# A change to a kernel

A Trainium2 kernel in raw Bass for eight cores. Each change is traced through the code before it is run; then its result is given, and at the end why.

## The inputs

From the reference program:

~~~python
kernel_name = 'mk_xattn_ffn_d2_seqx_r8_8f30dc'
~~~

The reference program's inputs, by name, type and shape, before any split over the cores:

~~~text
x: float32 [8, 128, 512]
ctx_4096: float32 [8, 128, 512]
mask_Bx1x4096_ff1: float32 [8, 1, 512]
mask_1x1xSxS2_ff0: float32 [1, 1, 128, 128]
L0_xattn_Wq: float32 [64, 128]
L0_xattn_bq: float32 [64]
L0_xattn_Wk: float32 [64, 128]
L0_xattn_bk: float32 [64]
L0_xattn_Wv: float32 [64, 128]
L0_xattn_bv: float32 [64]
L0_xattn_Wo: float32 [128, 64]
L0_xattn_bo: float32 [128]
L0_ffn_w_gate: float32 [1376, 512]
L0_ffn_w_up: float32 [1376, 512]
L0_ffn_w_down: float32 [512, 1376]
L1_xattn_Wq: float32 [4096, 512]
L1_xattn_Wk: float32 [1024, 512]
L1_xattn_Wv: float32 [1024, 512]
L1_xattn_Wo: float32 [512, 4096]
L1_xattn_q_norm_w: float32 [128]
L1_xattn_k_norm_w: float32 [128]
L1_ffn_w12: float32 [1024, 512]
L1_ffn_b12: float32 [1024]
L1_ffn_w3: float32 [512, 512]
L1_ffn_b3: float32 [512]
~~~

## The kernel

This version passes the check below. Parts that the changes do not touch are left out, as marked.

~~~python
from contextlib import ExitStack
import concourse.bass as bass
from concourse import mybir
F32 = mybir.dt.float32
FR = mybir.dt.float32r
ACT = mybir.ActivationFunctionType
ALU = mybir.AluOpType
AX_X = mybir.AxisListType.X
CORES = 8
P = 128
D = 512
KC = D // P
EPS = 1e-5
H0, DH0 = 8, 8
E0 = H0 * DH0
STACK = 32
NPATCH = D // P
MASKED = -1e30
LARGEST = 3e38
KVH, GROUP, HD = 8, 4, 128
INTER = 1376
NBLK = -(-INTER // D)
LASTW = INTER - (NBLK - 1) * D
STREAM = (["k0", "k1", "g0", "u0", "g1", "u1", "d0", "g2", "u2", "d1", "d2", "v0", "q0", "q1", "q2", "q3", "v1"]
          + [n for g in range(4, KVH) for n in (f"q{g}", f"o{g - 4}")]
          + [f"o{g}" for g in range(KVH - 4, KVH)] + ["G", "U", "D"])
AT = {name: i for i, name in enumerate(STREAM)}
WHOLE = ("k0", "k1", "v0", "v1")
WIDTH = {"g2": LASTW, "u2": LASTW}
PARTS = {"d2": -(-LASTW // P)}
STAGES, SPLITS = 10, 4
UNSPLIT = WHOLE + ("g0", "u0", "q0", "q1", "D")
FULL_OUT = (2, 3)
SPLIT = [n for n in STREAM if n not in UNSPLIT]
SPLIT_AT = {name: i for i, name in enumerate(SPLIT)}
SPLIT_PARTS = {name: (2, KC) if name == "G" else
               (0, 2) if name[0] == "o" and int(name[1]) not in FULL_OUT else
               (0, PARTS.get(name, KC)) for name in SPLIT}
UNITS = [(name, a, min(a + 2, SPLIT_PARTS[name][1])) for name in SPLIT for a in range(*SPLIT_PARTS[name], 2)]
def is_split(name, p):
    first, end = SPLIT_PARTS.get(name, (0, 0))
    return first <= p < end
def done_count(name, part=None):
    return max(i + 1 for i, (n, a, b) in enumerate(UNITS) if n == name and (part is None or a <= part < b))
def used(name):
    return AT[name] + 1
def turned_parts(n):
    return n + 1 + (n >= NBLK - 1)
DOWN = ["d0", "d1", "d2"]
GATE = ["g0", "g1", "g2"]
UP = ["u0", "u1", "u2"]
HALF = D // 2
BIAS_STEPS = (3, 4, 5)
STEPS = KVH + 3
MADE_TO = (("q3", 0), ("q4", 2), ("q5", 2), ("q6", 2), ("q7", 2), ("o4", 0), ("o5", 0), ("o6", 0), ("o7", 0), ("U", 0),
           ("U", 2))
def whole_outs(g):
    return sum(n not in FULL_OUT for n in range(g + 1))
def units_ahead(s):
    return done_count(*MADE_TO[s]) - (done_count(*MADE_TO[s - 1]) if s else done_count("q2"))
FILL = 13
def wait(eng, sem, value):
    if value > 0:
        eng.wait_ge(sem, value)
def build(nc, A, out):
    with ExitStack() as ctx:
        def alloc(stack):
            return lambda name, shape, dt=F32: stack.enter_context(nc.sbuf_tensor(name, shape, dt))
        ps = ctx.enter_context(nc.psum_tensor("ps", [P, 8, 512], F32))
        g_ = alloc(ctx)
        with nc.sbuf_tensor("stage", [P, STAGES, KC, D], F32) as stage:
            pass
        w_lo = g_("w_lo", [P, STAGES, KC, D], FR)
        w_hi = g_("w_hi", [P, SPLITS, KC, D], FR)
        x = g_("x", [P, D])
        xn = g_("xn", [P, D])
        hT = g_("hT", [P, KC, P])
        hT_hi = g_("hT_hi", [P, KC, P], FR)
        hT_lo = g_("hT_lo", [P, KC, P], FR)
        ctxT = g_("ctxT", [P, KC, P])
        ident = g_("ident", [P, P])
        neghalf = g_("neghalf", [P, KVH])
        stats = g_("stats", [P, 2, 6])
        sums = g_("sums", [P, 4])
# ... lines 85 to 98 left out
        ones = g_("ones", [1, P])
        ones_r = g_("ones_r", [1, P], FR)
        with ExitStack() as l0:
            a_ = alloc(l0)
# ... lines 103 to 120 left out
            o_raw = a_("o_raw", [P, 2, 4, P])
            rden0 = a_("rden0", [P, 2, 4 * GROUP])
            o_tile = a_("o_tile", [P, NPATCH, E0])
            gel = a_("gel", [P, 2, P])
# ... lines 125 to 129 left out
        with ExitStack() as l1:
# ... lines 131 to 134 left out
            with nc.sbuf_tensor("bias_in", [1, 3 * D], F32) as bias_in:
                pass
            bias_lo = a_("bias_lo", [1, 3 * D], FR)
            bias_hi = a_("bias_hi", [1, 3 * D], FR)
            silu = a_("silu", [P, 2, D])
            gated = a_("gated", [P, 2, D])
            gT = a_("gT", [P, KC, P])
            gT_hi = a_("gT_hi", [P, 2, KC, P], FR)
            gT_lo = a_("gT_lo", [P, 2, KC, P], FR)
            q_sq = a_("q_sq", [P, GROUP, HD])
            q_norm = a_("q_norm", [P, 2, GROUP, HD])
            qT = a_("qT", [P, 2, GROUP, P])
            qsum = a_("qsum", [P, GROUP])
            qvar = a_("qvar", [P, GROUP])
            rq = a_("rq", [P, GROUP])
            prob = a_("prob", [P, 2, GROUP, P])
            negmax = a_("negmax", [P, 2, GROUP])
            den = a_("den", [P, 2, GROUP])
            rden = a_("rden", [P, 2, GROUP])
            pT = a_("pT", [P, 2, GROUP, P])
            oT = a_("oT", [P, 2, 2, P])
            oT_hi = a_("oT_hi", [P, 2, GROUP, P], FR)
            oT_lo = a_("oT_lo", [P, 2, GROUP, P], FR)
        names = """x_in wst_in early_in ctxT_in ctx_in value_in late_in att_in out_written
            ident_zero ident_ready const_ready zeros_ready
            chunk_used
            stats_ready half_mean_ready squares_ready centered_ready mean_ready var_ready ln_rstd xn_ready ln_turned hT_ready hT_hi_ready hT_lo_ready hi_ready lo_ready q_eps_ready
            sel_zero sel_built sel_ready ones_built key_ready lo_bias_ready mask_step_ready
            mask_ready factor_ready neg_hi_ready k_stack_done q_stack_done k_stack_ready q_stack_ready q_max_ready
            v0_done v0_ready vaug_zero vaug_ready neg_zero s0_done max0_ready max_turned st0_done exp0_ready pv0_done
            o_raw_ready o_raw_turned rden0_ready o0_ready oT0_done gelu_ready wo0_done out_masked_ready half0_ready x_ready
            k_copied v_copied ksq_ready ksum_ready kvar_ready krstd_ready knorm_ready kT_done kT_copied
            silu_ready gated_ready g_turned gT_ready gT_hi_ready gT_lo_ready
            sq_ready qsum_ready qvar_ready rq_ready qnorm_ready q_turned qT_ready
            s_done masked_ready exp_ready rden_ready pn_ready p_turned pT_ready
            pv_done oT_ready oT_hi_ready oT_lo_ready oT_rest_ready
            bias_hi_ready bias_lo_ready neg_mask_ready""".split()
        S = {n: ctx.enter_context(nc.semaphore(n)) for n in names}
        k0_in = [ctx.enter_context(nc.semaphore(f"k0_in{p}")) for p in range(KC)]
        w_in = [ctx.enter_context(nc.semaphore(f"w_in{i}")) for i in range(STAGES)]
        K0_BANK, Q0_BANK, V0_BANK = 4, 6, 3
        S_BANKS = 0, 2, 4, 2
        MAX_BANKS = 0, 2
        ST_BANKS = 0, 4, 2, 0
        PV0_BANKS, TURN0_BANKS = (4, 2), (5, 3)
        KV_BANKS = 7, 6, 2, 6
        LN_BANKS = 4, 5
        GT_BANK, DOWN_BANK = 6, 7
        KT_BANKS = 4, 5
        Q_BANKS = 0, 1, 7
        G1T_BANKS = 6, 4
        QT_BANK, S_BANK, PT_BANK, OT_BANK, WO_BANK = 2, 3, 4, 5, 6
        def pair_cols(q):
            return slice(2 * P * q, 2 * P * (q + 1))
        def tiles(bank):
            return ps[:, bank:bank + 2, :].rearrange("p a (s n) -> p a s n", n=P)
        def heads(bank, n=GROUP):
            return ps[:, bank].rearrange("p (h d) -> p h d", h=n)
        def slot_of(name):
            return AT[name] % STAGES
        def chunk_in(eng, name):
            eng.wait_ge(w_in[slot_of(name)], 16 * (AT[name] // STAGES + (slot_of(name) > 0)))
        block = ctx.enter_context(nc.Block())
        @block.sync
        def _(sp):
            sp.dma_start(x[:], A["x"]).then_inc(S["x_in"], 16)
            sp.dma_start(wst[:], A["wst"]).then_inc(S["wst_in"], 16)
            sp.dma_start(ctx_nat[:], A["ctx"]).then_inc(S["ctx_in"], 16)
            sp.dma_start(wv0[:], A["wv0"]).then_inc(S["ctx_in"], 16)
            sp.dma_start(ctxT[:], A["ctxT"]).then_inc(S["ctxT_in"], 16)
            for p in range(KC):
                sp.dma_start(stage[:, 0, p], A["weights"][0, :, p]).then_inc(k0_in[p], 16)
            sp.dma_start(mask_b[:], A["mask"].partition_broadcast(P)).then_inc(S["late_in"], 16)
            sp.dma_start(wo0[:], A["wo0"]).then_inc(S["late_in"], 16)
            sp.dma_start(bo_col[:], A["bo0"]).then_inc(S["late_in"], 16)
            sp.dma_start(norm_w[:, 0:2], A["norm_w"]).then_inc(S["late_in"], 16)
            def chunk_load(c):
                name = STREAM[c]
                if c >= STAGES:
                    sp.wait_ge(S["chunk_used"], c - STAGES + 1)
                n, w = PARTS.get(name, KC), WIDTH.get(name, D)
                sp.dma_start(stage[:, slot_of(name), 0:n, :w], A["weights"][c, :, 0:n, :w])\
                  .then_inc(w_in[slot_of(name)], 16)
            for c in range(1, STAGES):
                chunk_load(c)
            for c in range(STAGES, len(STREAM)):
                if STREAM[c] == "q0":
                    sp.wait_ge(S["half0_ready"], 2)
                    sp.dma_start(mask1[:], A["mask1"]).then_inc(S["att_in"], 16)
# ... lines 224 to 229 left out
        def _(pool):
            V = nc.gpsimd
# ... lines 232 to 238 left out
            V.memset(neg_pad[:], 0.0).then_inc(S["neg_zero"], 1)
            pool.wait_ge(S["sel_zero"], 1)
            V.affine_select(out=sel_f32[:].rearrange("p (h c) -> p h c", c=STACK),
                            in_=sel_f32[:].rearrange("p (h c) -> p h c", c=STACK),
                            compare_op=ALU.not_equal, fill=1.0, base=-3 * DH0,
                            pattern=[[0, 4], [1, STACK]], channel_multiplier=-1).then_inc(S["sel_built"], 1)
            pool.wait_ge(S["ident_zero"], 1)
            V.affine_select(out=ident[:], in_=ident[:], compare_op=ALU.not_equal, fill=1.0, base=0,
                            pattern=[[-1, P]], channel_multiplier=1).then_inc(S["ident_ready"], 1)
            def ln_power(i):
                pool.wait_ge(S["var_ready"], i + 1)
                V.tensor_tensor(rstd[:], vareps[:], neghalf[:, 0:1], ALU.pow).then_inc(S["ln_rstd"], 1)
            pool.wait_ge(S["const_ready"], 2)
            pool.wait_ge(S["vaug_zero"], 1)
            V.memset(v_aug[:, :, :, DH0:DH0 + 1], 1.0).then_inc(S["vaug_ready"], 1)
            ln_power(0)
            ln_power(1)
            pool.wait_ge(S["k_copied"], 2)
            V.tensor_tensor(k_norm[:], k_raw[:], k_raw[:], ALU.mult).then_inc(S["ksq_ready"], 1)
            pool.wait_ge(S["kvar_ready"], 1)
            V.tensor_tensor(krstd[:], kvar[:], neghalf[:], ALU.pow).then_inc(S["krstd_ready"], 1)
            pool.wait_ge(S["krstd_ready"], 1)
            V.tensor_tensor(k_norm[:], k_raw[:], krstd[:].unsqueeze(2).broadcast_to([P, KVH, HD]), ALU.mult)\
             .then_inc(S["knorm_ready"], 1)
            for s in range(STEPS):
                if s < KVH:
                    pool.wait_ge(S["qvar_ready"], s + 1)
                    V.tensor_tensor(rq[:], qvar[:], neghalf[:, 0:GROUP], ALU.pow).then_inc(S["rq_ready"], 1)
                if 1 <= s <= KVH:
                    g = s - 1
                    pool.wait_ge(S["rden_ready"], g + 1)
                    V.tensor_tensor(prob[:, g % 2], prob[:, g % 2],
                                    rden[:, g % 2].unsqueeze(2).broadcast_to([P, GROUP, P]), ALU.mult)\
                     .then_inc(S["pn_ready"], 1)
                if s in BIAS_STEPS:
                    i = BIAS_STEPS.index(s)
                    cols = slice(i * D, (i + 1) * D)
                    pool.wait_ge(S["bias_hi_ready"], i + 1)
                    V.tensor_tensor(bias_lo[:, cols], bias_in[:, cols], bias_hi[:, cols].bitcast(F32), ALU.subtract)\
                     .then_inc(S["bias_lo_ready"], 1)
            ln_power(3)
        @block.scalar
        def _(act):
            def copy(o, i):
                return nc.scalar.activation(o, i, ACT.Copy)
            high_units = iter(UNITS)
            def hi(n):
                for _ in range(n):
                    name, a, b = next(high_units)
                    chunk_in(act, name)
                    if SPLIT_AT[name] >= SPLITS:
                        act.wait_ge(S["chunk_used"], used(SPLIT[SPLIT_AT[name] - SPLITS]))
                    s, w = SPLIT_AT[name] % SPLITS, WIDTH.get(name, D)
                    copy(w_hi[:, s, a:b, :w], stage[:, slot_of(name), a:b, :w]).then_inc(S["hi_ready"], 1)
            act.dma_start(mask_row[:], A["mask"]).then_inc(S["early_in"], 16)
            act.dma_start(stack_col[:], A["stack_col"]).then_inc(S["early_in"], 16)
            act.dma_start(bv0[:], A["bv0"].partition_broadcast(P)).then_inc(S["value_in"], 16)
            act.wait_ge(S["sel_built"], 1)
# ... lines 297 to 299 left out
            def stack_high(q, m):
                bank, sel = ((K0_BANK, 5), (Q0_BANK, 4))[m]
                act.wait_ge(S[("k_stack_done", "q_stack_done")[m]], q + 1)
                for g in range(2):
                    nc.scalar.activation(neg_hi[:, q, m, g], ps[:, bank + q * (m == 0), g * 2 * P:(g + 1) * 2 * P],
                                         ACT.Identity, bias=lo_bias[:, m, g:g + 1], scale=stack_col[:, sel:sel + 1])\
                      .then_inc(S["neg_hi_ready"], 1)
            def kv_copy(i):
                act.wait_ge(S["chunk_used"], used(WHOLE[i]))
                dst = (k_raw, v)[i // 2][:, 4 * (i % 2):4 * (i % 2) + 4]
                copy(dst, heads(KV_BANKS[i])).then_inc(S[("k_copied", "v_copied")[i // 2]], 1)
            def exp0(u):
                act.wait_ge(S["st0_done"], u + 1)
                nc.scalar.activation(pT0[:, u], tiles(ST_BANKS[u]), ACT.Exp, scale=float(DH0) ** -0.5)\
                  .then_inc(S["exp0_ready"], 1)
            def gelu0(q):
                act.wait_ge(S["oT0_done"], q + 1)
                nc.scalar.activation(gel[:, q], ps[:, PV0_BANKS[q], 0:P], ACT.Gelu).then_inc(S["gelu_ready"], 1)
# ... lines 318 to 327 left out
            def ln_evac(i):
                for half in range(2):
                    act.wait_ge(S["ln_turned"], 2 * i - 1 + half)
                    copy(hT[:, 2 * half:2 * half + 2], heads(LN_BANKS[half])[:, 0:2]).then_inc(S["hT_ready"], 1)
                act.wait_ge(S["hT_ready"], 2 * i)
                copy(hT_hi[:], hT[:]).then_inc(S["hT_hi_ready"], 1)
            def gate(n, bank, w=D):
                act.wait_ge(S["chunk_used"], used(GATE[n]))
                act.wait_ge(S["ln_rstd"], 2)
                wait(act, S["gated_ready"], n - 1)
                nc.scalar.activation(silu[:, n % 2, :w], ps[:, bank, :w], ACT.Silu, scale=rstd[:]).then_inc(S["silu_ready"], 1)
            def gated_evac(n, parts=KC, rows=P):
                act.wait_ge(S["g_turned"], n + 1)
                if n >= 2:
                    act.wait_ge(S["chunk_used"], used(DOWN[n - 2]))
                m = parts if rows == P else parts - 1
                last = copy(gT_hi[:, n % 2, 0:m], heads(GT_BANK)[:, 0:m])
                if rows < P:
                    last.then_inc(S["gT_hi_ready"], 1)
                    last = copy(gT_hi[:rows, n % 2, m], heads(GT_BANK)[:rows, m])
                last.then_inc(S["gT_hi_ready"], 1)
# ... lines 349 to 366 left out
            def squares(g):
                act.wait_ge(S["chunk_used"], used(f"q{g}"))
                wait(act, S["qsum_ready"], g)
                nc.scalar.activation(q_sq[:], heads(Q_BANKS[g % 3]), ACT.Square).then_inc(S["sq_ready"], 1)
            def turned_q(g):
                act.wait_ge(S["q_turned"], g + 1)
                wait(act, S["s_done"], g - 1)
                copy(qT[:, g % 2], heads(QT_BANK)).then_inc(S["qT_ready"], 1)
            def exponentials(g):
                act.wait_ge(S["masked_ready"], g + 1)
                for h in range(GROUP):
                    e = nc.scalar.activation(prob[:, g % 2, h], prob[:, g % 2, h], ACT.Exp,
                                             bias=negmax[:, g % 2, h:h + 1], scale=-1.0, accum_out=den[:, g % 2, h:h + 1])
                e.then_inc(S["exp_ready"], 1)
            def out_copies(g):
                act.wait_ge(S["pv_done"], g + 1)
                if g >= 2:
                    act.wait_ge(S["chunk_used"], used(f"o{g - 2}"))
                if g in FULL_OUT:
                    copy(oT_hi[:, g % 2], heads(OT_BANK)).then_inc(S["oT_hi_ready"], 1)
                else:
                    copy(oT[:, g % 2], heads(OT_BANK)[:, 2:4]).then_inc(S["oT_ready"], 1)
                    copy(oT_hi[:, g % 2, 0:2], heads(OT_BANK)[:, 0:2]).then_inc(S["oT_hi_ready"], 1)
            def bias_high(i):
                cols = slice(i * D, (i + 1) * D)
                act.wait_ge(S["att_in"], 32)
                copy(bias_hi[:, cols], bias_in[:, cols]).then_inc(S["bias_hi_ready"], 1)
                if i == 2:
                    copy(ones_r[:], ones[:]).then_inc(S["bias_hi_ready"], 1)
            nc.scalar.activation(exp_seen[:], ones[:, 0:1], ACT.Exp)
            squares(0)
# ... lines 398 to 419 left out
            ln_evac(3)
            act.wait_ge(S["chunk_used"], used("G"))
            nc.scalar.activation(silu[:, 0], ps[:, 0], ACT.Silu).then_inc(S["silu_ready"], 1)
            for j in range(2):
                act.wait_ge(S["g_turned"], NBLK + j + 1)
                copy(gT[:, 2 * j:2 * j + 2], heads(G1T_BANKS[j])[:, 0:2]).then_inc(S["gT_ready"], 1)
        @block.vector
        def _(dve):
            V = nc.vector
            low_units = iter(UNITS)
            def lo(n):
                for _ in range(n):
                    name, a, b = next(low_units)
                    dve.wait_ge(S["hi_ready"], done_count(name, b - 1))
                    at, s, w = slot_of(name), SPLIT_AT[name] % SPLITS, WIDTH.get(name, D)
                    V.tensor_tensor(w_lo[:, at, a:b, :w], stage[:, at, a:b, :w], w_hi[:, s, a:b, :w].bitcast(F32),
                                    ALU.subtract).then_inc(S["lo_ready"], 1)
            def ln_low(i):
                dve.wait_ge(S["hT_hi_ready"], i)
                V.tensor_tensor(hT_lo[:], hT[:], hT_hi[:].bitcast(F32), ALU.subtract).then_inc(S["hT_lo_ready"], 1)
            def gated_low(n, parts=KC, rows=P):
                dve.wait_ge(S["gT_hi_ready"], turned_parts(n))
                m = parts if rows == P else parts - 1
                last = V.tensor_tensor(gT_lo[:, n % 2, 0:m], heads(GT_BANK)[:, 0:m],
                                       gT_hi[:, n % 2, 0:m].bitcast(F32), ALU.subtract)
                if rows < P:
                    last.then_inc(S["gT_lo_ready"], 1)
                    last = V.tensor_tensor(gT_lo[:rows, n % 2, m], heads(GT_BANK)[:rows, m],
                                           gT_hi[:rows, n % 2, m].bitcast(F32), ALU.subtract)
                last.then_inc(S["gT_lo_ready"], 1)
            def add_and_sum(into, other, at):
                return V.tensor_tensor_reduce(out=into, in0=other, in1=into, scale=1.0, scalar=0.0, op0=ALU.add,
                                              op1=ALU.add, accum_out=sums[:, at:at + 1])
            def stats_of():
                V.bn_stats(stats[:, 0], x[:]).then_inc(S["stats_ready"], 1)
            def mean_of(i):
                dve.wait_ge(S["stats_ready"], 1 if i == 0 else 2)
                V.bn_aggr(meanvar[:], stats[:, 0:1]).then_inc(S["mean_ready"], 1)
                dve.wait_ge(S["mean_ready"], i + 1)
            def variance(i):
                V.tensor_scalar(vareps[:], meanvar[:, 1:2], EPS, None, ALU.add).then_inc(S["var_ready"], 1)
            def normalize(i, parts=1):
                dve.wait_ge(S["ln_rstd"], 1 if i == 0 else 3)
                n = D // parts
                for h in range(parts):
                    V.tensor_scalar(xn[:, h * n:(h + 1) * n], x[:, h * n:(h + 1) * n], meanvar[:, 0:1], rstd[:],
                                    ALU.subtract, ALU.mult).then_inc(S["xn_ready"], 1)
            def center(i):
                dve.wait_ge(S["mean_ready"], i + 1)
                for half in range(2):
                    cols = slice(half * HALF, (half + 1) * HALF)
                    V.tensor_scalar(xn[:, cols], x[:, cols], meanvar[:, 0:1], None, ALU.subtract).then_inc(S["xn_ready"], 1)
                dve.wait_ge(S["xn_ready"], 2 * i + 2)
                V.bn_stats(stats[:, 1], xn[:]).then_inc(S["squares_ready"], 1)
# ... lines 474 to 477 left out
                if i == 2:
                    dve.wait_ge(S["var_ready"], i + 1)
                    V.tensor_scalar(q_eps[:], vareps[:], EPS, None, ALU.mult).then_inc(S["q_eps_ready"], 1)
            dve.wait_ge(S["x_in"], 16)
            stats_of()
# ... lines 483 to 485 left out
            dve.wait_ge(S["early_in"], 32)
            V.tensor_scalar(mask_step[:], mask_row[:], 0.0, -MASKED, ALU.is_gt, ALU.mult).then_inc(S["mask_step_ready"], 1)
            for m, sel in ((0, 5), (1, 4)):
                V.tensor_scalar(lo_bias[:, m], stack_col[:, m:4:2], stack_col[:, sel:sel + 1], None, ALU.mult)\
# ... lines 490 to 493 left out
            def stack_rest(q, m):
                bank, dst = ((K0_BANK + q, k_stack), (Q0_BANK, q_stack))[m]
                dve.wait_ge(S["neg_hi_ready"], 4 * q + 2 * m + 2)
                for g in range(2):
                    V.scalar_tensor_tensor(dst[:, g, pair_cols(q)], ps[:, bank, g * 2 * P:(g + 1) * 2 * P],
                                           stack_col[:, 2 * g + m:2 * g + m + 1], neg_hi[:, q, m, g].bitcast(F32),
                                           ALU.add, ALU.add).then_inc(S[("k_stack_ready", "q_stack_ready")[m]], 1)
            def max0(u):
                q, half = divmod(u, 2)
                dve.wait_ge(S["s0_done"], u + 1)
                V.tensor_reduce(neg_pad[:, q].rearrange("p s (h c) -> p h s c", c=STACK)
                                [:, 2 * half:2 * half + 2, :, 3 * DH0 + 1],
                                tiles(S_BANKS[u]), AX_X, ALU.max, negate=True).then_inc(S["max0_ready"], 1)
            def q_max(q):
                dve.wait_ge(S["max_turned"], q + 1)
                stack = q_stack[:, :, pair_cols(q)].rearrange("p g (s n) -> p s g n", n=P)
                V.tensor_tensor(stack, ps[:, MAX_BANKS[q]].rearrange("p (s g n) -> p s g n", s=2, g=2),
                                stack.bitcast(F32), ALU.add)\
                 .then_inc(S["q_max_ready"], 1)
            def o_evac(q):
                dve.wait_ge(S["pv0_done"], q + 1)
                V.tensor_copy(o_raw[:, q], heads(PV0_BANKS[q])).then_inc(S["o_raw_ready"], 1)
            def out0(q):
                dve.wait_ge(S["o_raw_turned"], q + 1)
                o = ps[:, TURN0_BANKS[q]].rearrange("p (h c) -> p h c", c=STACK)
                V.reciprocal(rden0[:, q].unsqueeze(2), o[:, :, DH0:DH0 + 1]).then_inc(S["rden0_ready"], 1)
                dve.wait_ge(S["rden0_ready"], q + 1)
                V.tensor_tensor(o_tile[:, 2 * q:2 * q + 2].rearrange("p s (h e) -> p (s h) e", e=DH0), o[:, :, 0:DH0],
                                rden0[:, q].unsqueeze(2).broadcast_to([P, 4 * GROUP, DH0]), ALU.mult)\
                 .then_inc(S["o0_ready"], 1)
            def add0(q):
                dve.wait_ge(S["wo0_done"], q + 1)
                V.scalar_tensor_tensor(out_masked[:, q], ps[:, TURN0_BANKS[q], 0:2 * P], bo_col[:], mask_b[:, pair_cols(q)],
                                       ALU.add, ALU.mult).then_inc(S["out_masked_ready"], 1)
                dve.wait_ge(S["out_masked_ready"], q + 1)
                add_and_sum(x[:, pair_cols(q)], out_masked[:, q], q).then_inc(S["half0_ready"], 1)
                dve.wait_ge(S["half0_ready"], q + 1)
                if q == 0:
                    V.tensor_scalar(half_mean[:], sums[:, 0:1], 1.0 / D, None, ALU.mult).then_inc(S["half_mean_ready"], 1)
                else:
                    dve.wait_ge(S["half_mean_ready"], 1)
# ... lines 535 to 555 left out
            V.tensor_scalar(norm_w[:, 2:3], norm_w[:, 0:1], norm_w[:, 1:2], -float(HD) ** -0.5,
                            ALU.mult, ALU.mult).then_inc(S["factor_ready"], 1)
            o_evac(0)
            o_evac(1)
# ... lines 560 to 562 left out
            add0(1)
            def gate_up(n, bank, w=D):
                dve.wait_ge(S["silu_ready"], n + 1)
                dve.wait_ge(S["chunk_used"], used(UP[n]))
                wait(dve, S["g_turned"], n - 1)
                V.scalar_tensor_tensor(gated[:, n % 2, :w], ps[:, bank, :w], rstd[:], silu[:, n % 2, :w],
                                       ALU.mult, ALU.mult)\
                 .then_inc(S["gated_ready"], 1)
            def add_to_x(bank, last):
                dve.wait_ge(S["chunk_used"], used(last))
                V.tensor_tensor(x[:], x[:], ps[:, bank], ALU.add).then_inc(S["x_ready"], 1)
            center(1)
            ln_low(1)
            lo(4)
            gate_up(0, 1)
            lo(2)
            gated_low(0)
            dve.wait_ge(S["ksq_ready"], 1)
            V.tensor_reduce(ksum[:], k_norm[:], AX_X, ALU.add).then_inc(S["ksum_ready"], 1)
            dve.wait_ge(S["ksum_ready"], 1)
            V.tensor_scalar(kvar[:], ksum[:], 1.0 / HD, EPS, ALU.mult, ALU.add).then_inc(S["kvar_ready"], 1)
            lo(2)
            gate_up(1, 3)
            lo(2)
            gated_low(1)
            lo(2)
            gate_up(2, 1, LASTW)
            lo(2)
            gated_low(2, PARTS["d2"], LASTW % P)
            dve.wait_ge(S["chunk_used"], used("d2"))
            add_and_sum(x[:], ps[:, DOWN_BANK], 2).then_inc(S["x_ready"], 1)
            dve.wait_ge(S["x_ready"], 1)
            V.tensor_scalar(meanvar[:, 0:1], sums[:, 2:3], 1.0 / D, None, ALU.mult).then_inc(S["mean_ready"], 1)
            center(2)
            ln_low(2)
            lo(2)
            def variances(g):
                dve.wait_ge(S["sq_ready"], g + 1)
                V.tensor_reduce(qsum[:], q_sq[:], AX_X, ALU.add).then_inc(S["qsum_ready"], 1)
                dve.wait_ge(S["qsum_ready"], g + 1)
                wait(dve, S["rq_ready"], g)
                V.tensor_scalar(qvar[:], qsum[:], 1.0 / HD, q_eps[:], ALU.mult, ALU.add).then_inc(S["qvar_ready"], 1)
            def q_normalize(g):
                dve.wait_ge(S["rq_ready"], g + 1)
                wait(dve, S["q_turned"], g - 1)
                V.tensor_tensor(q_norm[:, g % 2], heads(Q_BANKS[g % 3]), rq[:].unsqueeze(2).broadcast_to([P, GROUP, HD]),
                                ALU.mult).then_inc(S["qnorm_ready"], 1)
            def mask_scores(g):
                dve.wait_ge(S["s_done"], g + 1)
                wait(dve, S["p_turned"], g - 1)
                for h in range(GROUP):
                    last = V.tensor_tensor_reduce(out=prob[:, g % 2, h], in0=heads(S_BANK)[:, h], in1=neg_mask[:],
                                                  scale=1.0, scalar=LARGEST, op0=ALU.add, op1=ALU.min,
                                                  accum_out=negmax[:, g % 2, h:h + 1])
                last.then_inc(S["masked_ready"], 1)
            def reciprocals(g):
                dve.wait_ge(S["exp_ready"], g + 1)
                V.reciprocal(rden[:, g % 2], den[:, g % 2]).then_inc(S["rden_ready"], 1)
            def turned_prob(g):
                dve.wait_ge(S["p_turned"], g + 1)
                wait(dve, S["pv_done"], g - 1)
                V.tensor_copy(pT[:, g % 2], heads(PT_BANK)).then_inc(S["pT_ready"], 1)
            def out_low(g):
                dve.wait_ge(S["oT_hi_ready"], g + 1)
                if g not in FULL_OUT:
                    dve.wait_ge(S["oT_ready"], whole_outs(g))
                if g >= 2:
                    dve.wait_ge(S["chunk_used"], used(f"o{g - 2}"))
                if g in FULL_OUT:
                    V.tensor_tensor(oT_lo[:, g % 2, 2:4], heads(OT_BANK)[:, 2:4], oT_hi[:, g % 2, 2:4].bitcast(F32),
                                    ALU.subtract).then_inc(S["oT_rest_ready"], 1)
                V.tensor_tensor(oT_lo[:, g % 2, 0:2], heads(OT_BANK)[:, 0:2], oT_hi[:, g % 2, 0:2].bitcast(F32),
                                ALU.subtract).then_inc(S["oT_lo_ready"], 1)
            dve.wait_ge(S["att_in"], 32)
            V.tensor_scalar(neg_mask[:], mask1[:], -1.0, None, ALU.mult).then_inc(S["neg_mask_ready"], 1)
            dve.wait_ge(S["neg_mask_ready"], 1)
            dve.wait_ge(S["q_eps_ready"], 1)
            variances(0)
            lo(1)
            q_normalize(0)
            variances(1)
            lo(1)
            q_normalize(1)
            mask_scores(0)
            lo(units_ahead(1) - 1)
            reciprocals(0)
            for s in range(2, STEPS):
                n = units_ahead(s)
                if s >= 3:
                    out_low(s - 3)
                if s < KVH:
                    variances(s)
                if s <= KVH:
                    mask_scores(s - 1)
                between = n // 2 if s >= KVH - 1 else n // 3
                lo(between)
                if s < KVH:
                    q_normalize(s)
                if s <= KVH + 1:
                    turned_prob(s - 2)
                if s <= KVH:
                    reciprocals(s - 1)
                lo(n - between)
            add_to_x(WO_BANK, f"o{KVH - 1}")
            dve.wait_ge(S["x_ready"], 2)
            stats_of()
            mean_of(3)
            variance(3)
            normalize(3, 2)
            ln_low(3)
            dve.wait_ge(S["silu_ready"], NBLK + 1)
            dve.wait_ge(S["chunk_used"], used("U"))
            for j in range(2):
                half = slice(j * HALF, (j + 1) * HALF)
                V.tensor_tensor(gated[:, j, :HALF], ps[:, 1, half], silu[:, 0, half], ALU.mult)\
                 .then_inc(S["gated_ready"], 1)
            add_to_x(DOWN_BANK, "D")
        @block.tensor
        def _(pe):
            T = nc.tensor
            def part(name, p, o, src, start, stop, cols=None, done=None):
                w, rows = WIDTH.get(name, D), src[0].shape[0]
                cols = cols or slice(0, w)
                if is_split(name, p):
                    s_hi, s_lo = src
                    pe.wait_ge(S["hi_ready"], done_count(name, p))
                    pe.wait_ge(S["lo_ready"], done_count(name, p))
                    m_hi = w_hi[:rows, SPLIT_AT[name] % SPLITS, p, cols]
                    T.matmul(o, s_hi, m_hi, start=start, stop=False)
                    T.matmul(o, s_lo, m_hi, start=False, stop=False)
                    last = T.matmul(o, s_hi, w_lo[:rows, slot_of(name), p, cols], start=False, stop=stop)
                else:
                    chunk_in(pe, name)
                    last = T.matmul(o, src[0], stage[:rows, slot_of(name), p, cols], start=start, stop=stop)
                if p == PARTS.get(name, KC) - 1 if done is None else done:
                    last.then_inc(S["chunk_used"], 1)
                return last
            def kv(name, p):
                i = WHOLE.index(name)
                if i == 0:
                    pe.wait_ge(S["ctxT_in"], 16)
                    pe.wait_ge(k0_in[p], 16)
                elif p == 0:
# ... lines 706 to 708 left out
                    elif i == 2:
                        pe.wait_ge(S["gated_ready"], 2)
                    else:
                        pe.wait_ge(S["gT_lo_ready"], turned_parts(2))
                last = T.matmul(ps[:, KV_BANKS[i]], ctxT[:, p], stage[:, slot_of(name), p], start=p == 0, stop=p == KC - 1)
                if p == KC - 1:
                    last.then_inc(S["chunk_used"], 1)
            def turn(bank, src, n=KC, w=P):
                for k in range(n):
                    last = T.transpose(heads(bank)[:, k], src(k), ident[:])
                return last
            pe.wait_ge(S["zeros_ready"], 1)
            def fill(bank, n):
                for _ in range(n):
                    T.matmul(ps[:, bank], zeros[:, 0:P], zeros[:], start=True, stop=True)
            fill(0, FILL)
            def values():
                pe.wait_ge(S["ctx_in"], 32)
                for n in range(NPATCH):
                    last = T.matmul(ps[:, V0_BANK, n * E0:(n + 1) * E0], ctx_nat[:, n * P:(n + 1) * P], wv0[:],
                                    start=True, stop=True)
                last.then_inc(S["v0_done"], 1)
            def group(g):
                return slice(g * 2 * P, (g + 1) * 2 * P)
            def k_stacks(q):
                pe.wait_ge(S["wst_in"], 16)
                pe.wait_ge(S["xn_ready"], q + 1)
                for g in range(2):
                    T.matmul(ps[:, K0_BANK + q, group(g)], wst[:, 2 * g], xn[:, pair_cols(q)], start=g == 0, stop=False)
                pe.wait_ge(S["sel_ready"], 1)
                pe.wait_ge(S["mask_ready"], 1)
                for g in range(2):
                    last = T.matmul(ps[:, K0_BANK + q, group(g)], sel_rows[:], key_rows[:, pair_cols(q)],
                                    start=False, stop=g == 1)
                last.then_inc(S["k_stack_done"], 1)
            def q_stacks(q):
                wait(pe, S["q_stack_ready"], 2 * q)
                for g in range(2):
                    last = T.matmul(ps[:, Q0_BANK, group(g)], wst[:, 2 * g + 1], xn[:, pair_cols(q)],
                                    start=g == 0, stop=g == 1)
                last.then_inc(S["q_stack_done"], 1)
            def score_tiles(bank, u, turned):
                q, half = divmod(u, 2)
                for s in range(4):
                    patch, grp = 2 * q + s // 2, s % 2
                    for a in range(2):
                        h = 2 * half + a
                        rows = slice(STACK * h, STACK * h + STACK)
                        cols = slice(patch * P, patch * P + P)
                        qs, ks = q_stack[rows, grp, cols], k_stack[rows, grp, cols]
                        last = T.matmul(tiles(bank)[:, a, s], ks if turned else qs, qs if turned else ks,
                                        start=True, stop=True)
                return last
            def scores(u):
                q = u // 2
                pe.wait_ge(S["k_stack_ready"], 2 * q + 2)
                pe.wait_ge(S["q_stack_ready"], 2 * q + 2)
                if u == 1:
                    pe.wait_ge(S["v0_ready"], 1)
                if u == 3:
                    pe.wait_ge(S["max0_ready"], 2)
                score_tiles(S_BANKS[u], u, False).then_inc(S["s0_done"], 1)
            def turn_max(q):
                pe.wait_ge(S["ident_ready"], 1)
                pe.wait_ge(S["max0_ready"], 2 * q + 2)
                for s in range(4):
                    last = T.transpose(heads(MAX_BANKS[q])[:, s], neg_pad[:, q, s], ident[:])
                last.then_inc(S["max_turned"], 1)
            def scores_turned(u):
                pe.wait_ge(S["q_max_ready"], u // 2 + 1)
                if u == 1:
                    pe.wait_ge(S["max0_ready"], 3)
                if u == 3:
                    pe.wait_ge(S["exp0_ready"], 1)
                score_tiles(ST_BANKS[u], u, True).then_inc(S["st0_done"], 1)
            def times_v0(q):
                pe.wait_ge(S["exp0_ready"], 2 * q + 2)
                for s in range(4):
                    for h in range(4):
                        half, a = divmod(h, 2)
                        last = T.matmul(heads(PV0_BANKS[q])[STACK * h:STACK * h + STACK, s],
                                        v_aug[:, 2 * q + s // 2, 4 * (s % 2) + h], pT0[:, 2 * q + half, a, s],
                                        start=True, stop=True)
                last.then_inc(S["pv0_done"], 1)
            def turn_raw(q):
                pe.wait_ge(S["o_raw_ready"], q + 1)
                turn(TURN0_BANKS[q], lambda s: o_raw[:, q, s]).then_inc(S["o_raw_turned"], 1)
            def turn_o0(q):
                pe.wait_ge(S["o0_ready"], q + 1)
                T.transpose(ps[:, PV0_BANKS[q], 0:P], o_tile[:, 2 * q:2 * q + 2].rearrange("p a e -> p (a e)"), ident[:])\
                 .then_inc(S["oT0_done"], 1)
            def out_patches(q):
                pe.wait_ge(S["late_in"], 16 * 4)
                pe.wait_ge(S["gelu_ready"], q + 1)
                for a in range(2):
                    last = T.matmul(ps[:, TURN0_BANKS[q], a * P:(a + 1) * P], wo0[:, a], gel[:, q],
                                    start=True, stop=True)
                last.then_inc(S["wo0_done"], 1)
# ... lines 807 to 836 left out
            kv("k1", 3)
            def ln_turn(i):
                for half in range(2):
                    pe.wait_ge(S["xn_ready"], 2 * i + 1 + half)
                    turn(LN_BANKS[half], lambda k: xn[:, (2 * half + k) * P:(2 * half + k + 1) * P], 2)\
                        .then_inc(S["ln_turned"], 1)
            def ln_wait(i, k):
                pe.wait_ge(S["hT_ready"], 2 * i - 1 + k // 2)
            def token_rows(name, k):
                i = 1 if name in GATE + UP else 2 if name[0] == "q" else 3
                if not is_split(name, k):
                    ln_wait(i, k)
                    return (hT[:, k],)
                pe.wait_ge(S["hT_hi_ready"], i)
                pe.wait_ge(S["hT_lo_ready"], i)
                return hT_hi[:, k], hT_lo[:, k]
            def project(name, bank, parts=range(KC), start=True):
                w = WIDTH.get(name, D)
                for k in parts:
                    part(name, k, ps[:, bank, :w], token_rows(name, k), start and k == 0, k == KC - 1)
            def turn_gated(n, w=D):
                pe.wait_ge(S["gated_ready"], n + 1)
                if n:
                    pe.wait_ge(S["gT_lo_ready"], turned_parts(n - 1))
                for k in range(-(-w // P)):
                    cols = min(P, w - k * P)
                    last = T.transpose(heads(GT_BANK)[:cols, k], gated[:, n % 2, k * P:k * P + cols], ident[:])
                last.then_inc(S["g_turned"], 1)
            def down(n, start, stop, w=D):
                pe.wait_ge(S["gT_lo_ready"], turned_parts(n))
                parts = -(-w // P)
                for k in range(parts):
                    rows = min(P, w - k * P)
                    part(DOWN[n], k, ps[:, DOWN_BANK], (gT_hi[:rows, n % 2, k], gT_lo[:rows, n % 2, k]),
                         start and k == 0, stop and k == parts - 1)
# ... lines 872 to 893 left out
            kv("v0", 3)
            def q_parts(g, parts):
                if g < KVH:
                    project(f"q{g}", Q_BANKS[g % 3], parts)
            def turn_q(g):
                pe.wait_ge(S["qnorm_ready"], g + 1)
                wait(pe, S["qT_ready"], g)
                turn(QT_BANK, lambda h: q_norm[:, g % 2, h]).then_inc(S["q_turned"], 1)
            def group_scores(g):
                pe.wait_ge(S["qT_ready"], g + 1)
                wait(pe, S["masked_ready"], g)
                for h in range(GROUP):
                    last = T.matmul(heads(S_BANK)[:, h], qT[:, g % 2, h], kT[:, g], start=True, stop=True)
                last.then_inc(S["s_done"], 1)
            def turn_prob(g):
                pe.wait_ge(S["pn_ready"], g + 1)
                wait(pe, S["pT_ready"], g)
                turn(PT_BANK, lambda h: prob[:, g % 2, h]).then_inc(S["p_turned"], 1)
            def times_v(g):
                if g == 0:
                    pe.wait_ge(S["v_copied"], 2)
                pe.wait_ge(S["pT_ready"], g + 1)
                wait(pe, S["oT_lo_ready"], g)
                T.matmul(ps[:, OT_BANK], v[:, g], pT[:, g % 2].rearrange("p h n -> p (h n)"), start=True, stop=True)\
                 .then_inc(S["pv_done"], 1)
            def output(g, parts):
                for h in parts:
                    if h < 2:
                        pe.wait_ge(S["oT_lo_ready"], g + 1)
                    elif g in FULL_OUT:
                        pe.wait_ge(S["oT_rest_ready"], FULL_OUT.index(g) + 1)
                    else:
                        pe.wait_ge(S["oT_ready"], whole_outs(g))
                    src = (oT_hi[:, g % 2, h], oT_lo[:, g % 2, h]) if is_split(f"o{g}", h) else (oT[:, g % 2, h - 2],)
                    part(f"o{g}", h, ps[:, WO_BANK], src, g == 0 and h == 2, g == KVH - 1 and h == 1, done=h == 1)
            q_parts(0, range(KC))
            q_parts(1, range(KC))
# ... lines 931 to 936 left out
            for s in range(2, STEPS):
# ... lines 938 to 940 left out
                    group_scores(s - 1)
                if s != 3:
                    q_parts(s + 1, range(2, KC))
                if s == 2:
                    kv("v1", 1)
                    kv("v1", 2)
                    kv("v1", 3)
                    q_parts(4, range(2))
                if s == KVH + 1:
                    turn_prob(s - 2)
                if s >= 3:
                    output(s - 3, range(2, GROUP))
                if s <= KVH:
                    turn_prob(s - 2)
                if s == 2:
                    q_parts(4, range(2, KC))
                if s >= 3:
                    output(s - 3, range(2))
                if s < KVH:
                    turn_q(s)
                if s <= KVH + 1:
                    times_v(s - 2)
            pe.wait_ge(S["bias_hi_ready"], 4)
            pe.wait_ge(S["bias_lo_ready"], 3)
            for i, bank in enumerate((0, 1, DOWN_BANK)):
                cols = slice(i * D, (i + 1) * D)
                T.matmul(ps[:, bank], ones_r[:], bias_hi[:, cols], start=True, stop=False)
                T.matmul(ps[:, bank], ones_r[:], bias_lo[:, cols], start=False, stop=False)
            ln_turn(3)
            project("G", 0, start=False)
            project("U", 1, start=False)
            for j in range(2):
                pe.wait_ge(S["gated_ready"], NBLK + j + 1)
                for k in range(2):
                    last = T.transpose(heads(G1T_BANKS[j])[:, k], gated[:, j, k * P:(k + 1) * P], ident[:])
                last.then_inc(S["g_turned"], 1)
            for k in range(KC):
                pe.wait_ge(S["gT_ready"], k // 2 + 1)
                part("D", k, ps[:, DOWN_BANK], (gT[:, k],), False, k == KC - 1)
def kernel(**inputs):
    import numpy as np
    import concourse.bacc as _bacc
    from concourse.bass_utils import run_bass_kernel_spmd as _run
    a = {k: np.asarray(v) for k, v in inputs.items()}
    def stack(w, group, parts):
        o = np.zeros((P,) + w.shape[1:], w.dtype)
        for h in range(4):
            for r in range(parts):
                at = STACK * h + DH0 * r
                o[at:at + DH0] = w[(4 * group + h) * DH0:(4 * group + h + 1) * DH0]
        return o
    wst = np.zeros((P, 4, P), np.float32)
    stack_col = np.zeros((P, 6), np.float32)
    mask_sel = np.zeros((1, P), np.float32)
    for grp in range(2):
        wst[:, 2 * grp] = stack(a["L0_xattn_Wk"], grp, 3).T
        wst[:, 2 * grp + 1] = stack(a["L0_xattn_Wq"], grp, 3).T
        stack_col[:, 2 * grp] = stack(a["L0_xattn_bk"], grp, 3)
        stack_col[:, 2 * grp + 1] = stack(a["L0_xattn_bq"], grp, 3)
        stack_col[3 * DH0::STACK, 2 * grp + 1] = 1.0
    for h in range(4):
        stack_col[STACK * h + DH0:STACK * h + 2 * DH0, 4] = -1.0
        stack_col[STACK * h + 2 * DH0:STACK * h + 3 * DH0, 5] = -1.0
    mask_sel[0, 3 * DH0::STACK] = 1.0
# ... lines 1005 to 1008 left out
    def put(name, w, row, col):
        block = w.T[row:row + D, col:col + D]
        for k in range(-(-block.shape[0] // P)):
            b = block[k * P:(k + 1) * P]
            weights[AT[name], :b.shape[0], k, :b.shape[1]] = b
# ... lines 1014 to 1051 left out
    A = {n[3:]: nc.dram_tensor(n, v.shape, mybir.dt.from_np(v.dtype), kind="ExternalInput").ap()
         for n, v in feeds[0].items()}
    out = nc.dram_tensor("out_0", (P, D), F32, kind="ExternalOutput").ap()
# ... lines 1055 to 1058 left out
~~~

## The check

Each version is built for the chip and then run in the instruction-level simulator with its race detector on. The run must end, and the outputs must be finite and agree with the reference within bounds. A version can fail by a data race, a semaphore race, a deadlock, NaN or inf, wrong values, a read of memory that it has not written, or a refusal by the build. The simulator fills memory that was never written with NaN and refuses most reads of bytes that still belong to an earlier tile.

## Change 1, to the kernel above

~~~diff
--- before.py
+++ after.py
@@ -29,7 +29,7 @@
 WIDTH = {"g2": LASTW, "u2": LASTW}
 PARTS = {"d2": -(-LASTW // P)}
 STAGES, SPLITS = 10, 4
-UNSPLIT = WHOLE + ("g0", "u0", "q0", "q1", "D")
+UNSPLIT = WHOLE + ("g0", "u0", "q0", "D")
 FULL_OUT = (2, 3)
 SPLIT = [n for n in STREAM if n not in UNSPLIT]
 SPLIT_AT = {name: i for i, name in enumerate(SPLIT)}
@@ -52,12 +52,12 @@
 HALF = D // 2
 BIAS_STEPS = (3, 4, 5)
 STEPS = KVH + 3
-MADE_TO = (("q3", 0), ("q4", 2), ("q5", 2), ("q6", 2), ("q7", 2), ("o4", 0), ("o5", 0), ("o6", 0), ("o7", 0), ("U", 0),
+MADE_TO = (("q2", 2), ("q4", 2), ("q5", 2), ("q6", 2), ("q7", 2), ("o4", 0), ("o5", 0), ("o6", 0), ("o7", 0), ("U", 0),
            ("U", 2))
 def whole_outs(g):
     return sum(n not in FULL_OUT for n in range(g + 1))
 def units_ahead(s):
-    return done_count(*MADE_TO[s]) - (done_count(*MADE_TO[s - 1]) if s else done_count("q2"))
+    return done_count(*MADE_TO[s]) - (done_count(*MADE_TO[s - 1]) if s else done_count("q1"))
 FILL = 13
 def wait(eng, sem, value):
     if value > 0:
@@ -168,7 +168,7 @@
             sq_ready qsum_ready qvar_ready rq_ready qnorm_ready q_turned qT_ready
             s_done masked_ready exp_ready rden_ready pn_ready p_turned pT_ready
             pv_done oT_ready oT_hi_ready oT_lo_ready oT_rest_ready
-            bias_hi_ready bias_lo_ready neg_mask_ready""".split()
+            bias_hi_ready bias_lo_ready up_half_done neg_mask_ready""".split()
         S = {n: ctx.enter_context(nc.semaphore(n)) for n in names}
         k0_in = [ctx.enter_context(nc.semaphore(f"k0_in{p}")) for p in range(KC)]
         w_in = [ctx.enter_context(nc.semaphore(f"w_in{i}")) for i in range(STAGES)]
@@ -183,6 +183,7 @@
         KT_BANKS = 4, 5
         Q_BANKS = 0, 1, 7
         G1T_BANKS = 6, 4
+        UP_BANKS = 1, 2
         QT_BANK, S_BANK, PT_BANK, OT_BANK, WO_BANK = 2, 3, 4, 5, 6
         def pair_cols(q):
             return slice(2 * P * q, 2 * P * (q + 1))
@@ -264,12 +265,6 @@
                 if s < KVH:
                     pool.wait_ge(S["qvar_ready"], s + 1)
                     V.tensor_tensor(rq[:], qvar[:], neghalf[:, 0:GROUP], ALU.pow).then_inc(S["rq_ready"], 1)
-                if 1 <= s <= KVH:
-                    g = s - 1
-                    pool.wait_ge(S["rden_ready"], g + 1)
-                    V.tensor_tensor(prob[:, g % 2], prob[:, g % 2],
-                                    rden[:, g % 2].unsqueeze(2).broadcast_to([P, GROUP, P]), ALU.mult)\
-                     .then_inc(S["pn_ready"], 1)
                 if s in BIAS_STEPS:
                     i = BIAS_STEPS.index(s)
                     cols = slice(i * D, (i + 1) * D)
@@ -618,6 +613,9 @@
             def reciprocals(g):
                 dve.wait_ge(S["exp_ready"], g + 1)
                 V.reciprocal(rden[:, g % 2], den[:, g % 2]).then_inc(S["rden_ready"], 1)
+                dve.wait_ge(S["rden_ready"], g + 1)
+                V.tensor_tensor(prob[:, g % 2], prob[:, g % 2], rden[:, g % 2].unsqueeze(2).broadcast_to([P, GROUP, P]),
+                                ALU.mult).then_inc(S["pn_ready"], 1)
             def turned_prob(g):
                 dve.wait_ge(S["p_turned"], g + 1)
                 wait(dve, S["pv_done"], g - 1)
@@ -638,7 +636,7 @@
             dve.wait_ge(S["neg_mask_ready"], 1)
             dve.wait_ge(S["q_eps_ready"], 1)
             variances(0)
-            lo(1)
+            lo(units_ahead(0))
             q_normalize(0)
             variances(1)
             lo(1)
@@ -671,10 +669,13 @@
             normalize(3, 2)
             ln_low(3)
             dve.wait_ge(S["silu_ready"], NBLK + 1)
-            dve.wait_ge(S["chunk_used"], used("U"))
             for j in range(2):
                 half = slice(j * HALF, (j + 1) * HALF)
-                V.tensor_tensor(gated[:, j, :HALF], ps[:, 1, half], silu[:, 0, half], ALU.mult)\
+                if j == 0:
+                    dve.wait_ge(S["up_half_done"], 1)
+                else:
+                    dve.wait_ge(S["chunk_used"], used("U"))
+                V.tensor_tensor(gated[:, j, :HALF], ps[:, UP_BANKS[j], :HALF], silu[:, 0, half], ALU.mult)\
                  .then_inc(S["gated_ready"], 1)
             add_to_x(DOWN_BANK, "D")
         @block.tensor
@@ -962,21 +963,32 @@
                     times_v(s - 2)
             pe.wait_ge(S["bias_hi_ready"], 4)
             pe.wait_ge(S["bias_lo_ready"], 3)
-            for i, bank in enumerate((0, 1, DOWN_BANK)):
-                cols = slice(i * D, (i + 1) * D)
-                T.matmul(ps[:, bank], ones_r[:], bias_hi[:, cols], start=True, stop=False)
-                T.matmul(ps[:, bank], ones_r[:], bias_lo[:, cols], start=False, stop=False)
-            ln_turn(3)
-            project("G", 0, start=False)
-            project("U", 1, start=False)
-            for j in range(2):
+            for bank, first, w in ((0, 0, D), (UP_BANKS[0], D, HALF), (UP_BANKS[1], D + HALF, HALF), (DOWN_BANK, 2 * D, D)):
+                T.matmul(ps[:, bank, :w], ones_r[:], bias_hi[:, first:first + w], start=True, stop=False)
+                T.matmul(ps[:, bank, :w], ones_r[:], bias_lo[:, first:first + w], start=False, stop=False)
+            def up_half(j, parts):
+                for k in parts:
+                    last = part("U", k, ps[:, UP_BANKS[j], :HALF], token_rows("U", k), False, k == KC - 1,
+                                cols=slice(j * HALF, (j + 1) * HALF), done=j == 1 and k == KC - 1)
+                return last
+            def turn_half(j):
                 pe.wait_ge(S["gated_ready"], NBLK + j + 1)
                 for k in range(2):
                     last = T.transpose(heads(G1T_BANKS[j])[:, k], gated[:, j, k * P:(k + 1) * P], ident[:])
                 last.then_inc(S["g_turned"], 1)
-            for k in range(KC):
+            def down_part(k):
                 pe.wait_ge(S["gT_ready"], k // 2 + 1)
                 part("D", k, ps[:, DOWN_BANK], (gT[:, k],), False, k == KC - 1)
+            ln_turn(3)
+            project("G", 0, start=False)
+            up_half(0, range(KC)).then_inc(S["up_half_done"], 1)
+            up_half(1, range(3))
+            turn_half(0)
+            up_half(1, range(3, KC))
+            down_part(0)
+            turn_half(1)
+            for k in range(1, KC):
+                down_part(k)
 def kernel(**inputs):
     import numpy as np
     import concourse.bacc as _bacc
~~~

### Trace

1. Hunks in order.
- `UNSPLIT` loses q1, which moves `SPLIT`, `SPLIT_AT`, `UNITS` and the `w_hi` slots.
- `MADE_TO[0]` becomes ("q2", 2), and the base of `units_ahead` becomes `done_count("q1")`.
- New semaphore `up_half_done`; new `UP_BANKS = 1, 2`.
- The GpSimd multiply of `prob` by `rden` goes; `reciprocals` on VectorE now does it and increments `pn_ready`.
- `lo(1)` becomes `lo(units_ahead(0))`.
- The last `gated` pair reads banks 1 and 2, under two different waits.
- The tail on TensorE is cut into halves: four bias pairs, `up_half`, `turn_half`, `down_part`.

2. Unit counts. STREAM has q0 = 12, q1 = 13, q2 = 14, q3 = 15, v1 = 16, q4 = 17, o0 = 18, q5 = 19. Ends in `UNITS` are now g1 2, u1 4, d0 6, g2 8, u2 10, d1 12, d2 14 (parts (0,2),(2,3)), q1 16, q2 18, q3 20, q4 22, o0 23, q5 25. VectorE before `variances(0)` issues 4+2+2+2+2+2+2 = 16 units, which equals `done_count("q1")`. `units_ahead(0)` = 18−16 = 2; `units_ahead(1)` = 22−18 = 4, taken as `lo(1)` and `lo(3)`; `units_ahead(2)` = 25−22 = 3. The sum ends at U's last unit, so `low_units` comes out exact.

3. Does ScalarE produce as many high units? Lines 398 to 419 are left out. The printed VectorE code before the change never calls `units_ahead(0)`, although the function has a branch for s = 0, so that branch has its use in unseen code. No guess beyond that; nothing printed contradicts a matching count.

4. Slots of `w_hi`. `act.wait_ge(S["chunk_used"], used(SPLIT[SPLIT_AT[name] - SPLITS]))`: q1 is at 7, slot 3, and waits for g2 (8). q2 is at 8 and waits for u2 (9). q3 waits for d1 (10), q4 for d2 (11), o0 for q1 (14), q5 for q2 (15). Each of those matmuls comes earlier on TensorE than the user needs, so no wait looks forward. A release by TensorE follows its wait on `lo_ready`, so the VectorE read of the old slot is over too.

5. The low half of q1. `w_lo` takes the bytes of `stage`, which was allocated and closed just before it, so q1's low part overwrites its own chunk in slot 3. `lo` first waits `hi_ready` at 15, 16; ScalarE waits `chunk_in` (w_in[3] at 32), and chunk 13 is loaded after chunk_used 4. The next load of slot 3 is q7 (23), after chunk_used 14, which q1's p = 3 matmul increments. Nothing still reads the raw q1: `part` now takes the split branch for all four parts, and `token_rows` returns `hT_hi`, `hT_lo` after waits at 2.

6. Can q1 or q2 now deadlock? `q_parts(1)` wants lo_ready 15 and 16, issued after `ln_low(2)` and before `variances(0)`. `squares(1)` wants chunk_used 14, which then arrives. q2 wants 17, 18, issued before `q_normalize(0)`; these need the high units only. q3's first unit is 19, before `q_normalize(1)` and `mask_scores(0)`; its second, 20, is after `mask_scores(0)`. Would TensorE need 20 before `group_scores(0)`? The printed loop has `q_parts(s + 1, range(2, KC))` at s = 2 behind `group_scores(s - 1)` = scores 1, later than scores 0. q3 also reuses bank 0 of q0, so it cannot precede `q_normalize(0)`. Lines 931 to 936 are left out, but the printed order leaves no ring.

7. The moved multiply. `rden_ready` is waited at g+1 by the same VectorE that raised it, which answers the Trainium skill's VectorE warning on a same-engine read-after-write. `den` and `prob` come after `exp_ready`. Only VectorE increments `pn_ready` now, once per g. Operands are SBUF, both starting at partition 0, so the quadrant hang does not arise. Order at s = 2: `turned_prob(0)` needs p_turned 1, hence pn_ready 1, from `reciprocals(0)` in front of the loop. At s = 5: `turned_prob(3)` uses `reciprocals(3)` of s = 4. At s = 8: `mask_scores(7)`, `turned_prob(6)`, `reciprocals(7)`; then s = 9 turns 7. `mask_scores(g)` waits p_turned g−1, so the next use of a `prob` half follows the transposes and therefore the multiply.

8. What did the removed GpSimd wait also protect? Its next `rq` write still waits qvar_ready s+1, raised by `variances(s)`, behind `q_normalize(s-1)` on VectorE. The s = 1 write already rested on just that wait. `bias_lo` has `bias_hi_ready`, and `ln_power(3)` has var_ready 4.

9. Tail banks. Bank 2 was `QT_BANK`: its last reader is ScalarE's `turned_q(7)`, and `group_scores(7)` waited qT_ready 8 on TensorE. Bank 1 held q7 (7 % 3 = 1): `turn_q(7)` waited qnorm_ready 8, itself behind `squares(7)`. Bias columns: bank 0 gets 0–511, bank 1 gets 512–767, bank 2 gets 768–1023, bank 7 gets 1024–1535, matching G, U, D. Per the skill's PSUM page, a `first_mm` clears written-bits over its whole bank; the two halves of U are in separate banks, so neither start clears the other's sum.

10. `up_half` counts. For j = 0, `done` is False for every k, so `part` adds no chunk_used increment and the returned last matmul carries `up_half_done` alone. For j = 1 only k = 3 has done = True: chunk_used reaches 31 = used("U"). D then gives 32, as `add_to_x(DOWN_BANK, "D")` wants. Both column slices, 0–255 and 256–511, use U's high and low parts before the slot is released.

11. Tail order. gated j = 0 reads bank 1 after up_half_done while TensorE writes bank 2: different banks. `turn_half(0)` waits gated_ready 4 (NBLK = 3) and writes bank 6, whose `add_to_x` read preceded layer norm 3. Then k = 3 of the second half raises 31, so gated_ready 5 can come. `down_part(0)` waits gT_ready 1, which needs only g_turned 4. `turn_half(1)` writes bank 4, whose `ln_evac(3)` reader raised hT_ready awaited earlier. `down_part(1)` needs 1; k = 2, 3 need 2. The sum in bank 7 starts with its bias and stays open across transposes in other banks. VectorE's j = 1 reads bank 2 after 31, when TensorE is done with that bank.

12. Forecast: no fault found in the printed lines. The riskiest new access is the bias matmul into bank 2, formerly `QT_BANK`; `pe.wait_ge(S["qT_ready"], g + 1)` in `group_scores(7)` closes it. The remaining doubt is the unseen ScalarE unit calls and TensorE's lines around step 1. The version is expected to pass.

Verdict before the run: it passes the check (chance of passing: 85 in 100).

### Result

The version passed the check.

## Why change 1 passed

A near version deadlocked:

~~~text
DeadlockException: Deadlock detected!
simulate(): machine quiescent with 16 timeline(s) still parked — deadlock:
  Core 0: PE is stuck at I-1957 (Matmult, kernel.py:692): lo_ready (Sem127) is 40 and must be >= 41. Everything found on this core that adds to it has run; DVE I-900 (TensorTensor, kernel.py:430) is the last in program order.
  Core 0: PL is stuck at I-2027 (EventSemaphore, just after kernel.py:251): barrier_Pool_Activation_PE_DVE_SP_gather (Sem96) is 0 and must be >= 4. ACT I-2018 (Drain, just after kernel.py:278) would add 1, bu
~~~

From that version to this one:

~~~diff
--- before.py
+++ after.py
@@ -637,5 +637,5 @@
             dve.wait_ge(S["q_eps_ready"], 1)
             variances(0)
-            lo(1)
+            lo(units_ahead(0))
             q_normalize(0)
             variances(1)
~~~

The easiest place to break is the hand-kept count of low-part units. `lo` draws from one iterator over `UNITS`, while TensorE waits for `done_count(name, p)` on `lo_ready`, so the VectorE calls must add up to exactly `len(UNITS)`.

Splitting q1 adds two units. Ends are now d2 14, q1 16, q2 18, U 41. VectorE makes 16 before `variances(0)`. With `MADE_TO[0]` at ("q2", 2) and base `done_count("q1")`, `units_ahead(0)` is 18 − 16 = 2. The later calls telescope from 18 to 41, with `units_ahead(1)` issued as `lo(1)` and `lo(units_ahead(1) - 1)`.

In the near version `lo(1)` stayed. It made 17 there, every later total was one short, and the sum ended at 40. The message says just this: PE's Matmult has `lo_ready` 40 and needs 41, and everything that adds to it has run. The wait is likely that of U's part 2, the first with `done_count` 41. Pool's barrier wait, with ACT's Drain named as a pending contributor, is probably a consequence.

In the kernel before the change `lo(1)` was right: ("q3", 0) gave 17, `done_count("q2")` gave 16, a difference of 1. The deciding rule, that units made must equal units awaited, comes from the code.

On a chip. No chip run of this version is shown, and a pass in the simulator leaves that open.

The trace in hindsight. The forecast was right. Step 2 decided it: 16 units before `variances(0)`, then 2, 4 and 3, and a sum that ends at U's last unit. Recounted, that unit is 41, the value the near version never reached.

Step 3 rested on left-out lines: ScalarE's unit calls are not printed. The run ended, so they cover every unit that was awaited. Step 6 also leaned on left-out TensorE lines around the first scores; the clean run shows no ring there in the simulator. The last step did not rank the unit count as the riskiest place, though step 2 had already closed it.

To carry over. When a change moves a weight into or out of a split list whose units an iterator hands out, add up every producer call, literal counts included, against the last unit the consumer awaits.
